# A change to a kernel

A Trainium2 kernel in Tile for eight cores. Each change is traced through the code before it is run; then its result is given, and at the end why.

## The inputs

From the reference program:

~~~python
kernel_name = 'mk_macaron_d2_jaxref_r8_66591e'
~~~

The reference program's inputs, by name, type and shape, before any split over the cores:

~~~text
L0_attn_x: bfloat16 [2, 1024, 128]
L0_attn_Wq: bfloat16 [1024, 128]
L0_attn_Wk: bfloat16 [1024, 128]
L0_attn_Wv: bfloat16 [1024, 128]
L0_attn_Wo: bfloat16 [128, 1024]
L0_ffn_weight: bfloat16 [128, 128]
L0_ffn_bias: bfloat16 [128]
L0_ffn_delta_w: bfloat16 [128, 4]
L0_ffn_delta_act: bfloat16 [1]
L1_attn_W_qkv: bfloat16 [128, 384]
L1_attn_b_qkv: bfloat16 [384]
L1_attn_W_proj: bfloat16 [128, 128]
L1_attn_b_proj: bfloat16 [128]
L1_ffn_gate_w: bfloat16 [16, 128]
L1_ffn_Wg: bfloat16 [16, 512, 128]
L1_ffn_Wu: bfloat16 [16, 512, 128]
L1_ffn_Wd: bfloat16 [16, 128, 512]
L1_ffn_Sg: bfloat16 [256, 128]
L1_ffn_Su: bfloat16 [256, 128]
L1_ffn_Sd: bfloat16 [128, 256]
~~~

## The kernel

This version passes the check below. Parts that the changes do not touch are left out, as marked.

~~~python
import math
import ml_dtypes
import numpy as np
import concourse.bass as bass
from concourse import mybir
ALU = mybir.AluOpType
ACT = mybir.ActivationFunctionType
AX = mybir.AxisListType
F32 = mybir.dt.float32
BF16 = mybir.dt.bfloat16
F16 = mybir.dt.float16
F32R = mybir.dt.float32r
I32 = mybir.dt.int32
LN2 = math.log(2.0)
CORES = [list(range(8))]
SHIFTS = [25, 20, 15, 10, 5]
def input_shard_spec():
    c8 = ("core_a", "core_b", "hbm")
    return {
        "L0_attn_x": (None, c8, None),
        "L0_attn_Wq": (c8, None),
        "L0_attn_Wk": (c8, None),
        "L0_attn_Wv": (c8, None),
        "L0_attn_Wo": (None, c8),
        "L1_ffn_Wg": (c8, None, None),
        "L1_ffn_Wu": (c8, None, None),
        "L1_ffn_Wd": (c8, None, None),
    }
def _bf(a):
    return np.asarray(a, np.float32).astype(ml_dtypes.bfloat16)
def _split3(v):
    v = np.asarray(v, np.float64)
    out = []
    for _ in range(3):
        p = np.asarray(v).astype(np.float16).astype(np.float64)
        out.append(p)
        v = v - p
    return out
BF_COLS = {}
F_COLS = {}
def _pack(parts, cols):
    off = 0
    mats = []
    for name, m in parts:
        full = np.zeros((128, m.shape[1]), np.float64)
        full[: m.shape[0]] = m
        cols[name] = (off, m.shape[0], m.shape[1])
        off += m.shape[1]
        mats.append(full)
    return np.concatenate(mats, 1)
def _tables():
    k = np.arange(128)
    ident = np.eye(128)
    tri = (k[None, :] >= k[:, None]).astype(float)
    strict = (k[:, None] < k[None, :]).astype(float)
# ... lines 56 to 65 left out
    blk1 = (thr[:, None] // 64 == np.arange(2)[None]).astype(float)
    blk2 = ((thr[:, None] // 32 == np.arange(4)[None]) & (thr[:, None] % 32 < 8)).astype(float)
    tri65 = np.concatenate([prefix.astype(float), np.ones((1, 64))], 0)
    iota = np.tile(np.arange(256)[None], (128, 1))
    e_of, thr_of, ch_of = k // 64, (k % 64) // 2, k % 2
    rows = np.arange(96) % 32
# ... lines 72 to 78 left out
    bf = _pack(
        [
            ("ident", ident),
            ("tri", tri),
            ("strict", strict),
            ("negi", -1024.0 * ident),
# ... lines 85 to 118 left out
    qc = np.zeros((8, 128, 1024))
# ... lines 120 to 137 left out
class Kern:
    def __init__(self, tc, ins, outs):
        self.tc, self.nc, self.ins, self.outs = tc, tc.nc, ins, outs
    def bf(self, name):
        o, r, w = BF_COLS[name]
        return self.cbf[0:r, o : o + w]
    def f(self, name):
        o, r, w = F_COLS[name]
        return self.cf[0:r, o : o + w]
    def gather(self, dst, src):
        with self.tc.collective(replica_groups=CORES, shared_outs=[dst[:]], sems=1) as cc:
            (recv,) = cc.sems
            cc.remote_dma_broadcast_einops(dst[:], src[:], remote_sem=recv, repeat="R p f -> S p R f")
            cc.wait_inc(recv, 16, acquire=[dst[:]])
    def alltoall(self, dst, src):
        with self.tc.collective(replica_groups=CORES, shared_outs=[dst[:]], sems=1) as cc:
            (recv,) = cc.sems
            cc.remote_dma_broadcast_einops(dst[:], src[:], remote_sem=recv, rearrange="R p S f -> S p R f")
            cc.wait_inc(recv, 16, acquire=[dst[:]])
    def setup(self):
        nc, C, ins = self.nc, self.C, self.ins
        self.x = self.W.tile([128, 2, 128], F32, name="x0", tag="x0", bufs=1)
        self.xin = C.tile([128, 2, 128], BF16, name="xin")
        nc.sync.dma_start(out=self.xin[:], in_=ins["L0_attn_x"][:, :, :].rearrange("t p d -> p t d"))
        small = C.tile([128, 8], BF16, name="small")
# ... lines 163 to 165 left out
        self.wq0 = C.tile([128, 128], BF16, name="wq0")
        nc.sync.dma_start(out=self.wq0[:], in_=ins["L0_ffn_weight"][:, :])
        self.cf = C.tile([128, self.tb_f.shape[1]], F32, name="cf")
        self.cbf = C.tile([128, self.tb_bf.shape[1]], BF16, name="cbf")
        nc.sync.dma_start(out=self.cf[:, 0:162], in_=self.tb_f[:, 0:162])
        nc.sync.dma_start(out=self.cbf[:], in_=self.tb_bf[:, :])
        self.bias0 = C.tile([1, 128], BF16, name="bias0")
        nc.scalar.dma_start(out=self.bias0[:], in_=ins["L0_ffn_bias"][None, :])
        nc.vector.tensor_copy(out=self.x[:], in_=self.xin[:])
        self.id16 = C.tile([128, 128], F16, name="id16")
        nc.vector.tensor_copy(out=self.id16[:], in_=self.bf("ident"))
        self.rawa = C.tile([128, 4, 128], BF16, name="rawa")
        for i, w in enumerate(("Wq", "Wk", "Wv", "Wo")):
            nc.sync.dma_start(out=self.rawa[:, i, :], in_=ins["L0_attn_" + w][:, :])
    def setup_late(self):
        nc, C, ins = self.nc, self.C, self.ins
        raw = self.W.tile([128, 16, 2, 256], BF16, name="rawm", tag="sel", bufs=1)
# ... lines 183 to 188 left out
        raws = C.tile([128, 3, 2, 128], BF16, name="raws")
# ... lines 190 to 192 left out
        rawg = C.tile([16, 128], BF16, name="rawg")
# ... lines 194 to 197 left out
        self.ints = C.tile([128, self.tb_i.shape[1]], I32, name="ints")
        nc.sync.dma_start(out=self.ints[:], in_=self.tb_i[:, :])
        pid = nc.sync.partition_id()
        self.al = C.tile([128, 2304], F16, name="al")
# ... lines 202 to 204 left out
        self.wpad = C.tile([128, 2, 2, 32], BF16, name="wpad")
        nc.gpsimd.memset(self.wpad[:], 0.0)
        self.bcol = C.tile([128, 2], BF16, name="bcol")
# ... lines 208 to 216 left out
        self.wv2 = C.tile([128, 16], BF16, name="wv2")
        nc.sync.dma_start(out=self.wv2[:], in_=wqkv[:, bass.ds(pid * 16 + 256, 16)])
        self.bv2 = C.tile([128, 16], BF16, name="bv2")
        nc.sync.dma_start(out=self.bv2[:], in_=bqkv[bass.ds(pid * 16 + 256, 16)][None, :].to_broadcast([128, 16]))
        self.wproj = C.tile([128, 128], BF16, name="wproj")
        nc.sync.dma_start(out=self.wproj[:], in_=ins["L1_attn_W_proj"][:, :])
        self.bproj = C.tile([1, 128], BF16, name="bproj")
        nc.sync.dma_start(out=self.bproj[:], in_=ins["L1_attn_b_proj"][None, :])
    def prep_moe_weights(self):
        nc, C = self.nc, self.C
        ident = self.bf("ident")
        self.wT = C.tile([128, 2, 3, 512], BF16, name="wT")
        for e in range(2):
            for i in range(3):
                ps = self.P.tile([128, 4, 128], BF16, name="pst", tag="t")
                for t in range(4):
                    nc.tensor.transpose(ps[:, t, :], self.raw[:, e, i, t, :], ident)
                nc.vector.tensor_copy(out=self.wT[:, e, i, :], in_=ps[:].rearrange("p a b -> p (a b)"))
        self.sT = C.tile([128, 3, 2, 128], BF16, name="sT")
        for i in range(3):
            ps = self.P.tile([128, 2, 128], BF16, name="pst2", tag="t")
            for t in range(2):
                nc.tensor.transpose(ps[:, t, :], self.raws[:, i, t, :], ident)
            nc.vector.tensor_copy(out=self.sT[:, i], in_=ps[:])
        self.gT = C.tile([128, 16], BF16, name="gT")
        ps = self.P.tile([128, 16], BF16, name="pst3", tag="t")
        nc.tensor.transpose(ps[:], self.rawg[:], ident[0:16, 0:16])
        nc.vector.tensor_copy(out=self.gT[:], in_=ps[:])
    def layernorm(self, x, out):
        nc, W = self.nc, self.W
        nt = x.shape[1]
        st = W.tile([128, nt, 6], F32, name="st", tag=f"st{nt}", bufs=2)
        mv = W.tile([128, nt, 2], F32, name="mv", tag=f"mv{nt}", bufs=2)
# ... lines 250 to 252 left out
        rs = W.tile([128, 2, nt], F32, name="rs", tag=f"rs{nt}", bufs=2)
# ... lines 254 to 260 left out
    def transpose_split(self, xn, dst, t):
        nc = self.nc
        ps = self.P.tile([128, 128], F32, name="psts", tag="t")
        nc.tensor.transpose(ps[:], xn, self.f("identf"))
        nc.scalar.copy(out=dst[:, 0, t, :], in_=ps[:])
        nc.vector.tensor_tensor(out=dst[:, 1, t, :], in0=ps[:], in1=dst[:, 0, t, :], op=ALU.subtract)
    def quant(self, x, nb, out, inv_mul, scale_mul, tag):
        nc, W = self.nc, self.W
        def t(shape, dt, n):
            return W.tile(shape, dt, name=tag + n, tag="q" + n + str(nb), bufs=2)
# ... lines 271 to 278 left out
        nc.vector.reciprocal(out=inv[:], in_=p2[:])
        def mul(o, a, m):
            if isinstance(m, float) or m.shape[1] == 1:
                nc.vector.tensor_scalar(out=o, in0=a, scalar1=m, scalar2=None, op0=ALU.mult)
            else:
                nc.vector.tensor_tensor(out=o, in0=a, in1=m, op=ALU.mult)
        mul(inv[:], inv[:], inv_mul)
        sc = t([128, nb], F32, "sc")
# ... lines 287 to 299 left out
    def prep_qffn(self):
        nc, C = self.nc, self.C
        th = C.tile([128, 5], F32, name="th")
        nc.scalar.activation(out=th[:], in_=self.small[:, 0:5], func=ACT.Tanh, scale=4.0)
        dp = C.tile([128, 5], F32, name="dp")
        nc.scalar.activation(out=dp[:], in_=th[:], func=ACT.Exp, scale=0.5 * LN2)
        dm = C.tile([128, 5], F32, name="dm")
# ... lines 307 to 309 left out
        ws = C.tile([128, 5], F32, name="ws")
# ... lines 311 to 313 left out
        wf = C.tile([128, 4, 32], F32, name="wf")
        nc.vector.tensor_copy(out=wf[:].rearrange("p a b -> p (a b)"), in_=self.wq0[:])
        wq = C.tile([128, 4, 32], F32, name="wqq")
        self.quant(wf[:], 4, wq[:], dm[:, 0:4], ws[:, 0:4], "w")
        ps = self.P.tile([128, 128], F32, name="pswq", tag="t")
        nc.tensor.transpose(ps[:], wq[:].rearrange("p a b -> p (a b)"), self.f("identf"))
        self.wqT = C.tile([128, 2, 128], BF16, name="wqT")
        nc.vector.tensor_copy(out=self.wqT[:, 0, :], in_=ps[:])
        nc.vector.tensor_tensor(out=self.wqT[:, 1, :], in0=ps[:], in1=self.wqT[:, 0, :], op=ALU.subtract)
        self.hbias = C.tile([1, 128], BF16, name="hbias")
        nc.vector.tensor_scalar(out=self.hbias[:], in0=self.bias0[:], scalar1=0.5, scalar2=None, op0=ALU.mult)
    def qffn(self, x, out):
        nc, W = self.nc, self.W
        nt = x.shape[1]
        nb = 4 * nt
        xn = W.tile([128, nt, 128], F32, name="xnq", tag=f"xnq{nt}", bufs=2)
        self.layernorm(x, xn)
        y = W.tile([128, nt, 128], BF16, name="yq", tag=f"yq{nt}", bufs=2)
        self.quant(
            xn[:].rearrange("p t (b i) -> p (t b) i", i=32), nb, y[:].rearrange("p t (b i) -> p (t b) i", i=32),
            self.ainv, 0.25, "a",
        )
        ps = self.P.tile([128, nt, 128], BF16, name="pstr", tag="t")
        for t in range(nt):
            nc.tensor.transpose(ps[:, t, :], y[:, t, :], self.bf("ident"))
        yT = W.tile([128, nt, 128], BF16, name="yT", tag=f"yT{nt}", bufs=2)
        nc.scalar.copy(out=yT[:], in_=ps[:])
        ps = self.P.tile([128, nt, 128], F32, name="psf", tag="t")
        for t in range(nt):
            for i in range(2):
                nc.tensor.matmul(ps[:, t, :], yT[:, t, :], self.wqT[:, i, :], start=(i == 0), stop=False)
            nc.tensor.matmul(ps[:, t, :], self.bf("ones")[0:1, :], self.hbias[:], start=False, stop=True)
        nc.vector.tensor_tensor(out=out, in0=ps[:], in1=x, op=ALU.add)
    def prep_attn1(self):
        nc, C = self.nc, self.C
        ps = self.P.tile([128, 3, 128], BF16, name="psw", tag="t")
        for i in range(3):
            nc.tensor.transpose(ps[:, i, :], self.rawa[:, i, :], self.bf("ident"))
        self.waT = C.tile([128, 3, 128], BF16, name="waT")
        nc.vector.tensor_copy(out=self.waT[:], in_=ps[:])
        self.wo = C.tile([65, 2, 129], BF16, name="wo")
        nc.gpsimd.memset(self.wo[:], 0.0)
        nc.gpsimd.memset(self.wo[64:65, :, 128:129], 1.0)
        ps = self.P.tile([64, 2, 128], BF16, name="pswo", tag="t")
        for h in range(2):
            nc.tensor.transpose(ps[:, h, :], self.rawa[:, 3, 64 * h : 64 * h + 64], self.bf("ident"))
        nc.vector.tensor_copy(out=self.wo[0:64, :, 0:128], in_=ps[:])
        self.v1 = C.tile([128, 16, 2, 65], F32R, name="v1")
# ... lines 362 to 364 left out
    def attn1_qkv(self, x):
        nc, W, P = self.nc, self.W, self.P
        xn = W.tile([128, 2, 128], F32, name="xna", tag="xna", bufs=1)
        self.layernorm(x, xn)
        xT = W.tile([128, 2, 2, 128], F16, name="xTa", tag="xTa", bufs=1)
        for t in range(2):
            self.transpose_split(xn[:, t, :], xT, t)
        allT = W.tile([128, 8, 512], F16, name="allT", tag="allT", bufs=1)
        self.gather(allT, xT[:].rearrange("p h t d -> p (h t d)"))
        self.at = allT[:].rearrange("p r (h t d) -> p r h t d", h=2, t=2)
        qk = W.tile([128, 2, 2048], F32, name="qk1", tag="big", bufs=1)
        return qk[:, 0, :], qk[:, 1, :]
    def attn1_proj(self, b, qT, kT):
        nc, P, at = self.nc, self.P, self.at
        for c in range(2):
            ps = P.tile([128, 2, 512], F32, name="psqk", tag="mm")
            for i in (1, 0):
                for hl in range(2):
                    nc.tensor.matmul(
                        ps[:, i, :], self.waT[:, i, :], at[:, 4 * c : 4 * c + 4, hl, b, :],
                        start=(hl == 0), stop=(hl == 1),
                    )
            lo = 1024 * b + 512 * c
            if b == 0:
                nc.scalar.copy(out=kT[:, lo : lo + 512], in_=ps[:, 1])
            else:
                nc.vector.tensor_copy(out=kT[:, lo : lo + 512], in_=ps[:, 1])
            nc.vector.tensor_copy(out=qT[:, lo : lo + 512], in_=ps[:, 0])
            ps = P.tile([128, 4, 2, 64], F32, name="psv", tag="t")
            for t in range(4):
                for hl in range(2):
                    nc.tensor.matmul(
                        ps[:, t].rearrange("p a b -> p (a b)"), at[:, 4 * c + t, hl, b, :], self.waT[:, 2, :],
                        start=(hl == 0), stop=(hl == 1),
                    )
            dst = self.v1[:, 8 * b + 4 * c : 8 * b + 4 * c + 4, :, 0:64]
            if b == 0:
                nc.scalar.copy(out=dst, in_=ps[:])
            else:
                nc.vector.tensor_copy(out=dst, in_=ps[:])
    def attn1_finish(self, send, x, out):
        nc, W = self.nc, self.W
        recv = W.tile([128, 8, 128], F32, name="recv", tag="arecv", bufs=2)
        self.alltoall(recv, send)
        sm = W.tile([128, 128], F32, name="asum", tag="asum", bufs=2)
        nc.vector.tensor_reduce(out=sm[:], in_=recv[:].rearrange("p r d -> p d r"), axis=AX.X, op=ALU.add)
        nc.vector.tensor_tensor(out=out[:, 0, :], in0=sm[:], in1=x[:, 0, :], op=ALU.add)
    def attn1_units(self, b, qc, qT, kT):
        nc, W, P = self.nc, self.W, self.P
        q0 = 512 * qc
        units = [[(kb, q0, 512, 0)] for kb in range(4 * qc)]
        d = 4 * qc
        units += [
            [(d, q0, 512, 0)],
            [(d + 1, q0 + 128, 384, 0), (d + 3, q0 + 384, 128, 384)],
            [(d + 2, q0 + 256, 256, 0)],
        ]
        last = d + 2
        acc = [P.tile([65, 512], F32, name=f"acc{h}", tag="o") for h in range(2)]
        for segs in units:
            n = sum(s[2] for s in segs)
            ps = P.tile([128, 2, 512], F32, name="pss", tag="mm")
            for kb, qs, w, off in segs:
                for h in range(2):
                    nc.tensor.matmul(
                        ps[:, h, off : off + w],
                        kT[64 * h : 64 * h + 64, 1024 * b + 128 * kb : 1024 * b + 128 * kb + 128],
                        qT[64 * h : 64 * h + 64, 1024 * b + qs : 1024 * b + qs + w],
                        start=True, stop=True,
                    )
            th = W.tile([128, 2, 512], F32, name="tanh", tag="tanh", bufs=2)
            nc.scalar.activation(out=th[:, :, 0:n], in_=ps[:, :, 0:n], func=ACT.Tanh, scale=1.0 / 400.0)
            pr = W.tile([128, 2, 512], F32R, name="pr", tag="pr", bufs=4)
            nc.scalar.activation(out=pr[:, :, 0:n], in_=th[:, :, 0:n], func=ACT.Exp, scale=50.0)
            for kb, qs, w, off in segs:
                if kb * 128 == qs:
                    for h, eng in ((0, nc.vector), (1, nc.gpsimd)):
                        eng.tensor_tensor(
                            out=pr[:, h, off : off + 128], in0=pr[:, h, off : off + 128], in1=self.bf("tri"),
                            op=ALU.mult,
                        )
            for kb, qs, w, off in segs:
                for h in range(2):
                    nc.tensor.matmul(
                        acc[h][:, qs - q0 : qs - q0 + w], self.v1[:, 8 * b + kb, h, :], pr[:, h, off : off + w],
                        start=(kb == 0), stop=(kb == last), skip_group_check=True,
                    )
        return acc
    def attn1_tail(self, qc, acc, send, last):
        nc, W, P = self.nc, self.W, self.P
        hi = W.tile([65, 2, 512], BF16, name="ohi", tag="ohi", bufs=2)
        lo = W.tile([65, 2, 512], BF16, name="olo", tag="olo", bufs=2)
        for h in range(2):
            if last:
                nc.scalar.copy(out=hi[:, h, :], in_=acc[h][:])
            else:
                nc.vector.tensor_copy(out=hi[:, h, :], in_=acc[h][:])
            nc.vector.tensor_tensor(out=lo[:, h, :], in0=acc[h][:], in1=hi[:, h, :], op=ALU.subtract)
        for j in range(4):
            pw = P.tile([128, 2, 129], F32, name="pwo", tag="t")
            for h in range(2):
                for i, src in enumerate((hi, lo)):
                    nc.tensor.matmul(
                        pw[:, h, :], src[:, h, 128 * j : 128 * j + 128], self.wo[:, h, :],
                        start=(i == 0), stop=(i == 1), skip_group_check=True,
                    )
            rc = W.tile([128, 2, 1], F32, name="rc", tag="rc", bufs=2)
            nc.vector.reciprocal(out=rc[:], in_=pw[:, :, 128:129])
            tmp = W.tile([128, 128], F32, name="wtmp", tag="wtmp", bufs=2)
            if last:
                nc.scalar.mul(out=tmp[:], in_=pw[:, 0, 0:128], mul=rc[:, 0])
            else:
                nc.vector.tensor_scalar(
                    out=tmp[:], in0=pw[:, 0, 0:128], scalar1=rc[:, 0], scalar2=None, op0=ALU.mult
                )
            nc.vector.scalar_tensor_tensor(
                out=send[:, 4 * qc + j, :], in0=pw[:, 1, 0:128], scalar=rc[:, 1], in1=tmp[:],
                op0=ALU.mult, op1=ALU.add,
            )
    def attn2_qkv(self, x):
        nc, W, P = self.nc, self.W, self.P
        xn = W.tile([128, 2, 128], F32, name="xna2", tag="xna", bufs=1)
        self.layernorm(x, xn)
        pst = P.tile([128, 2, 128], F32, name="pst2a", tag="t")
        xT = W.tile([128, 256], F16, name="xTa2", tag="xTa2", bufs=1)
        for t in range(2):
            nc.tensor.transpose(pst[:, t, :], xn[:, t, :], self.f("identf"))
        nc.vector.tensor_copy(out=xT[:], in_=pst[:].rearrange("p a b -> p (a b)"))
        allT = W.tile([128, 8, 256], F16, name="allT2", tag="allT", bufs=1)
        self.gather(allT, xT)
        at = allT[:].rearrange("p r (t d) -> p r t d", t=2)
        qk = []
        for i in range(2):
            ps = P.tile([128, 2, 512], F32, name="psqk2", tag="mm")
            for c in range(2):
                for g in range(4):
                    nc.tensor.matmul(
                        ps[32 * g : 32 * g + 32, c, :], self.wpad[:, i, g % 2, :],
                        at[:, 4 * c : 4 * c + 4, g // 2, :], start=True, stop=True, tile_position=(0, 32 * g),
                    )
            t = W.tile([128, 1024], F16, name=f"qk2{i}", tag=f"qk2{i}", bufs=1)
            nc.vector.scalar_tensor_tensor(
                out=t[:], in0=ps[:].rearrange("p a b -> p (a b)"), scalar=self.bcol[:, i : i + 1],
                in1=self.al[:, 1024 * i : 1024 * i + 1024], op0=ALU.add, op1=ALU.add,
            )
            qk.append(t)
        qT, kT = qk
        v2 = W.tile([128, 16, 2, 9], F16, name="v2", tag="v2", bufs=1)
        nc.gpsimd.memset(v2[:, :, :, 8:9], 1.0)
        pv = P.tile([128, 16, 2, 8], F32, name="psv2", tag="t")
        for t in range(16):
            nc.tensor.matmul(
                pv[:, t].rearrange("p a b -> p (a b)"), at[:, t % 8, t // 8, :], self.wv2[:],
                start=True, stop=True,
            )
        for h in range(2):
            nc.vector.tensor_tensor(
                out=v2[:, :, h, 0:8], in0=pv[:, :, h, :],
                in1=self.bv2[:, 8 * h : 8 * h + 8].unsqueeze(1).to_broadcast([128, 16, 8]), op=ALU.add,
            )
        return qT, kT, v2
    def attn2_batch(self, b, qT, kT, v2, x, out):
        nc, W, P = self.nc, self.W, self.P
        eh = self.al[:, 2048:2304].rearrange("p (h t) -> p h t", h=2)
        send = W.tile([128, 8, 2, 8], F16, name="send2", tag="send2", bufs=2)
        for qc in range(2):
            acc = P.tile([128, 4, 2, 9], F32, name="acc2", tag="o")
            first = True
            for sb in range(8):
                ps = P.tile([128, 2, 512], F32, name="pss2", tag="mm")
                cut = min(max(128 * (sb + 1) - 512 * qc, 0), 512)
                for lo, hi, rows in ((0, cut, 8), (cut, 512, 14)):
                    if hi <= lo:
                        continue
                    for h in range(2):
                        g = 32 * (2 * b + h)
                        nc.tensor.matmul(
                            ps[:, h, lo:hi], kT[g : g + rows, 128 * sb : 128 * sb + 128],
                            qT[g : g + rows, 512 * qc + lo : 512 * qc + hi], start=True, stop=True,
                            tile_position=(g, 0),
                        )
                pr = W.tile([128, 2, 512], BF16, name="pr2", tag="pr2", bufs=3)
                nc.scalar.activation(out=pr[:], in_=ps[:], func=ACT.Exp, scale=1.0 / math.sqrt(8.0))
                if sb // 4 == qc:
                    o = 128 * (sb % 4)
                    nc.vector.tensor_tensor(
                        out=pr[:, :, o : o + 128], in0=pr[:, :, o : o + 128], in1=eh, op=ALU.mult
                    )
                for qt in range(4):
                    for h in range(2):
                        nc.tensor.matmul(
                            acc[:, qt, h, :], pr[:, h, 128 * qt : 128 * qt + 128], v2[:, 8 * b + sb, h, :],
                            start=first, stop=(sb == 7), skip_group_check=True,
                        )
                        first = False
            rc = W.tile([128, 4, 2, 1], F32, name="rc2", tag="rc2", bufs=2)
            nc.vector.reciprocal(out=rc[:], in_=acc[:, :, :, 8:9])
            nc.vector.tensor_tensor(
                out=send[:, 4 * qc : 4 * qc + 4], in0=acc[:, :, :, 0:8],
                in1=rc[:].to_broadcast([128, 4, 2, 8]), op=ALU.mult,
            )
        recv = W.tile([128, 8, 16], F16, name="recv2", tag="recv2", bufs=2)
        self.alltoall(recv, send[:].rearrange("p s h d -> p s (h d)"))
        pt = P.tile([128, 128], F16, name="pty", tag="t")
        nc.tensor.transpose(pt[:], recv[:].rearrange("p r f -> p (r f)"), self.id16[:])
        yT = W.tile([128, 128], F16, name="yT2", tag="yT2", bufs=2)
        nc.vector.tensor_copy(out=yT[:], in_=pt[:])
        ps = P.tile([128, 128], F32, name="psy", tag="t")
        nc.tensor.matmul(ps[:], yT[:], self.wproj[:], start=True, stop=False)
        nc.tensor.matmul(ps[:], self.bf("ones")[0:1, :], self.bproj[:], start=False, stop=True)
        nc.vector.tensor_tensor(out=out[:, 0, :], in0=ps[:], in1=x[:, 0, :], op=ALU.add)
    def moe(self, x, out):
        nc, W, P = self.nc, self.W, self.P
        ident = self.bf("ident")
        ones = self.bf("ones")
        xn = W.tile([128, 2, 128], F32, name="xnm", tag="xna", bufs=1)
        self.layernorm(x, xn)
        xs = W.tile([128, 256], F16, name="xsm", tag="xsm", bufs=1)
        nc.gpsimd.tensor_copy(out=xs[:], in_=xn[:].rearrange("p t d -> p (t d)"))
        xall = W.tile([128, 8, 256], F16, name="xall", tag="xall", bufs=1)
        self.gather(xall, xs)
        xT2 = W.tile([128, 2, 2, 128], F16, name="xTm", tag="xTa", bufs=1)
# ... lines 587 to 589 left out
        pl = P.tile([128, 2, 16], F32, name="pl", tag="t")
# ... lines 591 to 593 left out
        mx = W.tile([128, 2, 1], F32, name="mx", tag="mx", bufs=2)
        nc.vector.tensor_reduce(out=mx[:], in_=pl[:], axis=AX.X, op=ALU.max)
        lg = W.tile([128, 2, 16], F32, name="lg", tag="lg", bufs=2)
# ... lines 597 to 599 left out
        nc.vector.reciprocal(out=mx[:], in_=mx[:])
        sc = W.tile([128, 8, 2, 2], F32, name="sc", tag="sc", bufs=2)
# ... lines 602 to 605 left out
        scol = W.tile([128, 8, 4], F32, name="scol", tag="scol", bufs=1)
        self.alltoall(scol, sc[:].rearrange("p s t e -> p s (t e)"))
        sflat = scol[:].rearrange("p r f -> p (r f)")
        s3p = W.tile([128, 3, 32], BF16, name="s3p", tag="s3p", bufs=1)
        res = W.tile([128, 32], F32, name="res", tag="res", bufs=1)
# ... lines 611 to 614 left out
        pt = P.tile([96, 128], BF16, name="ptr", tag="t")
        nc.tensor.transpose(pt[:], s3p[:].rearrange("p a b -> p (a b)"), ident)
        sT = W.tile([96, 128], BF16, name="srt", tag="srt", bufs=1)
        nc.vector.tensor_copy(out=sT[:], in_=pt[:])
        pr = P.tile([128, 2, 512], F32, name="prow", tag="mm")
# ... lines 620 to 624 left out
        rows = W.tile([128, 2, 512], F32, name="rows", tag="rows", bufs=1)
# ... lines 626 to 631 left out
        junk = W.tile([128, 1024], BF16, name="junk", tag="junk", bufs=1)
        for r in range(nr + 1):
            last = r == nr
            cnt = W.tile([128, 2], F16, name="cnt", tag="cnt", bufs=2)
# ... lines 636 to 646 left out
            pc = P.tile([128, 64], F32, name="pc", tag="t")
# ... lines 648 to 654 left out
            fl = W.tile([128, 64], F32, name="fl", tag="fl", bufs=2)
# ... lines 656 to 659 left out
            base = W.tile([128, 1], F32, name="base", tag="base", bufs=2)
            nc.vector.tensor_reduce(out=base[:], in_=fl[:], axis=AX.X, op=ALU.max)
            bi = base[:].bitcast(I32)
            if r < nr - 1:
                ncand = W.tile([128, 1], I32, name="ncand", tag="ncand", bufs=2)
                nc.vector.tensor_tensor(out=ncand[:], in0=own[:, r + 1 : r + 2], in1=bi, op=ALU.bitwise_or)
                ncrow = W.tile([128, 64], I32, name="ncrow", tag="ncrow", bufs=2)
# ... lines 667 to 670 left out
            elif r < nr:
                ulp = W.tile([128, 1], I32, name="ulp", tag="ulp", bufs=2)
                nc.vector.tensor_scalar(out=ulp[:], in0=bi, scalar1=0x7F800000, scalar2=None, op0=ALU.bitwise_and)
                uf = ulp[:].bitcast(F32)
                ncand = W.tile([128, 1], F32, name="ncandf", tag="ncandf", bufs=2)
# ... lines 676 to 678 left out
                ncrow = W.tile([128, 64], F32, name="ncrowf", tag="ncrowf", bufs=2)
# ... lines 680 to 683 left out
        prhs = W.tile([128, 2], F32, name="prhs", tag="prhs", bufs=2)
        nc.vector.tensor_scalar(out=prhs[:], in0=self.f("pick"), scalar1=base[:], scalar2=None, op0=ALU.mult)
        pth = P.tile([128, 2], F32, name="pth", tag="t")
        nc.tensor.matmul(pth[:], self.f("onesf"), prhs[:], start=True, stop=True)
        thr = W.tile([128, 2], F32, name="thr", tag="thr", bufs=2)
# ... lines 689 to 691 left out
        mk = W.tile([128, 2, 16, 2], BF16, name="mk", tag="mk", bufs=1)
# ... lines 693 to 695 left out
        ptot = P.tile([64, 1], F32, name="ptot", tag="t")
# ... lines 697 to 699 left out
        ppos = P.tile([128, 64], F32, name="ppos", tag="t")
        nc.tensor.matmul(ppos[:], self.bf("strict"), mkf, start=True, stop=False)
        nc.tensor.matmul(ppos[:], self.bf("negi"), mkf, start=False, stop=False)
        nc.tensor.matmul(ppos[:], totb[:], self.bf("tri65"), start=False, stop=True)
        pos = W.tile([128, 32], F32, name="pos", tag="pos", bufs=1)
# ... lines 705 to 707 left out
        posb = W.tile([128, 16, 2], BF16, name="posb", tag="posb", bufs=1)
        nc.vector.tensor_copy(out=posb[:].rearrange("p t e -> p (t e)"), in_=pos[:])
        sbf = W.tile([128, 32], F16, name="sbf", tag="sbf", bufs=1)
        nc.vector.tensor_copy(out=sbf[:], in_=sflat)
        sel = W.tile([128, 16, 2, 256], BF16, name="sel", tag="sel", bufs=1)
        pg = P.tile([128, 512], F32, name="pg", tag="o")
# ... lines 714 to 724 left out
        xg = W.tile([128, 512], F16, name="xg", tag="xg", bufs=1)
        nc.scalar.copy(out=xg[:, 0:256], in_=pg[:, 0:256])
        nc.vector.tensor_copy(out=xg[:, 256:512], in_=pg[:, 256:512])
        selT = W.tile([128, 4, 2048], BF16, name="selT", tag="big", bufs=1)
        prow = W.tile([128, 2048], BF16, name="posrow", tag="allT", bufs=1)
        for q in range(4):
            pp = P.tile([128, 4, 128], F32, name="pp", tag="t")
# ... lines 732 to 743 left out
        psh = P.tile([128, 2, 2, 256], F32, name="psh", tag="mm")
# ... lines 745 to 747 left out
        sg = W.tile([128, 2, 256], F16, name="sg", tag="sg", bufs=1)
        nc.scalar.activation(out=sg[:], in_=psh[:, 0], func=ACT.Gelu)
        sh = W.tile([128, 2, 256], F16, name="sh", tag="sh", bufs=1)
        nc.vector.tensor_tensor(out=sh[:], in0=psh[:, 1], in1=sg[:], op=ALU.mult)
        hT = W.tile([128, 2, 4, 256], F16, name="hT", tag="hT", bufs=1)
        for e in range(2):
            pgu = []
            for i in range(2):
                ps = P.tile([128, 4, 256], F32, name=f"pgu{i}", tag="mm")
# ... lines 757 to 762 left out
            ge = W.tile([128, 4, 256], F16, name="ge", tag="ge", bufs=2)
            nc.scalar.activation(out=ge[:], in_=pgu[0][:], func=ACT.Gelu)
            nc.vector.tensor_tensor(out=hT[:, e], in0=pgu[1][:], in1=ge[:], op=ALU.mult)
        pw = P.tile([128, 4], F32, name="pw", tag="t")
# ... lines 767 to 774 left out
        wcol = W.tile([128, 4], F32, name="wcol", tag="wcol", bufs=1)
        nc.vector.tensor_copy(out=wcol[:], in_=pw[:])
        po = P.tile([128, 4, 128], F32, name="po", tag="o")
# ... lines 778 to 785 left out
        eo = W.tile([128, 4, 128], F16, name="eo", tag="eo", bufs=1)
# ... lines 787 to 789 left out
        msend = W.tile([128, 8, 256], F16, name="msend", tag="send", bufs=1)
        for q in range(4):
            ps = P.tile([128, 4, 128], F32, name="psc", tag="t")
# ... lines 793 to 804 left out
        recv = W.tile([128, 8, 256], F16, name="mrecv", tag="recv", bufs=1)
        self.alltoall(recv, msend)
        pf = P.tile([128, 2, 128], F32, name="pf", tag="o")
# ... lines 808 to 822 left out
    def finish(self, x):
        nc, W = self.nc, self.W
        xb = W.tile([128, 256], BF16, name="xb", tag="xb", bufs=1)
        nc.vector.tensor_copy(out=xb[:], in_=x.rearrange("p t d -> p (t d)"))
        every = W.tile([128, 8, 256], BF16, name="every", tag="recv", bufs=1)
        self.gather(every, xb)
        ev = every[:].rearrange("p r (t d) -> p r t d", t=2)
        for t, eng in ((0, nc.sync), (1, nc.scalar)):
            eng.dma_start(out=self.outs[0][t].rearrange("(r p) d -> p r d", p=128), in_=ev[:, :, t, :])
    def debug(self, name, x):
        if "dbg_" + name in self.ins:
            self.nc.sync.dma_start(out=self.ins["dbg_" + name][:, :], in_=x)
    def run(self):
        tc, nc = self.tc, self.nc
        bf, f, ints = _tables()
# ... lines 838 to 841 left out
        with (
            tc.tile_pool(name="const", bufs=1) as self.C,
            tc.tile_pool(name="work", bufs=2) as self.W,
            tc.tile_pool(name="psum", bufs=2, space=bass.MemoryType.PSUM) as self.P,
        ):
            self.setup()
            self.setup_late()
            self.totb = self.C.tile([65, 128], BF16, name="totb")
            nc.gpsimd.memset(self.totb[64:65, :], 1024.0)
            self.prep_qffn()
            newx = lambda n: self.W.tile([128, 2, 128], F32, name=n, tag=n, bufs=1)
# ... lines 853 to 857 left out
            qT, kT = self.attn1_qkv(x1[:])
            x2, x3 = newx("x2"), newx("x3")
            self.prep_moe_weights()
            self.attn1_proj(0, qT, kT)
            sends = [self.W.tile([128, 8, 128], F32, name="send", tag="asend", bufs=2) for _ in range(2)]
            for b in range(2):
                one = slice(b, b + 1)
                for qc in range(2):
                    acc = self.attn1_units(b, qc, qT, kT)
                    if (b, qc) == (0, 0):
                        self.attn1_proj(1, qT, kT)
                    self.attn1_tail(qc, acc, sends[b], (b, qc) == (1, 1))
                    if (b, qc) == (1, 0):
                        self.qffn(x2[:, 0:1], x3[:, 0:1])
                self.attn1_finish(sends[b], x1[:, one], x2[:, one])
            self.qffn(x2[:, 1:2], x3[:, 1:2])
            dbg("x2", x2)
            dbg("x3", x3)
            x4 = newx("x4")
            self.moe(x3[:], x4[:])
            dbg("x4", x4)
            x5 = newx("x5")
            qT, kT, v2 = self.attn2_qkv(x4[:])
            for b in range(2):
                self.attn2_batch(b, qT, kT, v2, x4[:, b : b + 1], x5[:, b : b + 1])
            dbg("x5", x5)
            x6 = newx("x6")
            self.moe(x5[:], x6[:])
            self.finish(x6[:])
def kernel(tc, ins, outs):
    Kern(tc, ins, outs).run()
~~~

## The check

Each version is built for the chip and then run in the instruction-level simulator with its race detector on. The run must end, and the outputs must be finite and agree with the reference within bounds. A version can fail by a data race, a semaphore race, a deadlock, NaN or inf, wrong values, a read of memory that it has not written, or a refusal by the build. The simulator fills memory that was never written with NaN and refuses most reads of bytes that still belong to an earlier tile. Tile gives a tile its slot at its first write; tiles of one tag take their slots in the order in which the code first writes them, while other ready work may be reordered; a deadlock over slots is found when the kernel is built.

## Change 1, to the kernel above

~~~diff
--- before.py
+++ after.py
@@ -409,7 +409,7 @@
         sm = W.tile([128, 128], F32, name="asum", tag="asum", bufs=2)
         nc.vector.tensor_reduce(out=sm[:], in_=recv[:].rearrange("p r d -> p d r"), axis=AX.X, op=ALU.add)
         nc.vector.tensor_tensor(out=out[:, 0, :], in0=sm[:], in1=x[:, 0, :], op=ALU.add)
-    def attn1_units(self, b, qc, qT, kT):
+    def attn1_units(self, b, qc, qT, kT, hook=None):
         nc, W, P = self.nc, self.W, self.P
         q0 = 512 * qc
         units = [[(kb, q0, 512, 0)] for kb in range(4 * qc)]
@@ -421,8 +421,7 @@
         ]
         last = d + 2
         acc = [P.tile([65, 512], F32, name=f"acc{h}", tag="o") for h in range(2)]
-        for segs in units:
-            n = sum(s[2] for s in segs)
+        def scores(segs):
             ps = P.tile([128, 2, 512], F32, name="pss", tag="mm")
             for kb, qs, w, off in segs:
                 for h in range(2):
@@ -432,10 +431,17 @@
                         qT[64 * h : 64 * h + 64, 1024 * b + qs : 1024 * b + qs + w],
                         start=True, stop=True,
                     )
+            return ps
+        ps = scores(units[0])
+        for i, segs in enumerate(units):
+            n = sum(s[2] for s in segs)
+            nxt = scores(units[i + 1]) if i + 1 < len(units) else None
             th = W.tile([128, 2, 512], F32, name="tanh", tag="tanh", bufs=2)
             nc.scalar.activation(out=th[:, :, 0:n], in_=ps[:, :, 0:n], func=ACT.Tanh, scale=1.0 / 400.0)
             pr = W.tile([128, 2, 512], F32R, name="pr", tag="pr", bufs=4)
             nc.scalar.activation(out=pr[:, :, 0:n], in_=th[:, :, 0:n], func=ACT.Exp, scale=50.0)
+            if i == 0 and hook is not None:
+                hook()
             for kb, qs, w, off in segs:
                 if kb * 128 == qs:
                     for h, eng in ((0, nc.vector), (1, nc.gpsimd)):
@@ -449,7 +455,80 @@
                         acc[h][:, qs - q0 : qs - q0 + w], self.v1[:, 8 * b + kb, h, :], pr[:, h, off : off + w],
                         start=(kb == 0), stop=(kb == last), skip_group_check=True,
                     )
+            ps = nxt
         return acc
+    def attn1_true_max(self, b, qT, kT, send):
+        nc, W, P = self.nc, self.W, self.P
+        for qt in range(8):
+            n = 128 * (qt + 1)
+            hi = W.tile([65, 2, 512], BF16, name="fhi", tag="ohi", bufs=2)
+            lo = W.tile([65, 2, 512], BF16, name="flo", tag="olo", bufs=2)
+            for h in range(2):
+                hs = slice(64 * h, 64 * h + 64)
+                th = W.tile([128, 1024], F32, name="fth", tag="tanh", bufs=2)
+                for c in range(0, n, 512):
+                    w = min(512, n - c)
+                    ps = P.tile([128, 512], F32, name="fps", tag="t")
+                    nc.tensor.matmul(
+                        ps[:, 0:w], qT[hs, 1024 * b + 128 * qt : 1024 * b + 128 * qt + 128],
+                        kT[hs, 1024 * b + c : 1024 * b + c + w], start=True, stop=True,
+                    )
+                    nc.scalar.activation(out=th[:, c : c + w], in_=ps[:, 0:w], func=ACT.Tanh, scale=1.0 / 400.0)
+                nc.vector.scalar_tensor_tensor(
+                    out=th[:, n - 128 : n], in0=self.bf("strict"), scalar=-1e4, in1=th[:, n - 128 : n],
+                    op0=ALU.mult, op1=ALU.add,
+                )
+                nm = W.tile([128, 1], F32, name="fnm", tag="fnm", bufs=2)
+                nc.vector.tensor_reduce(out=nm[:], in_=th[:, 0:n], axis=AX.X, op=ALU.max)
+                nc.vector.tensor_scalar(out=nm[:], in0=nm[:], scalar1=-50.0, scalar2=None, op0=ALU.mult)
+                nc.scalar.activation(out=th[:, 0:n], in_=th[:, 0:n], func=ACT.Exp, scale=50.0, bias=nm[:])
+                pT = W.tile([128, 2, 512], F32R, name="fpT", tag="pr", bufs=4)
+                for c in range(0, n, 512):
+                    w = min(512, n - c)
+                    pt = P.tile([128, 512], F32, name="fpt", tag="t")
+                    for k in range(0, w, 128):
+                        nc.tensor.transpose(pt[:, k : k + 128], th[:, c + k : c + k + 128], self.f("identf"))
+                    nc.vector.tensor_copy(out=pT[:, c // 512, 0:w], in_=pt[:, 0:w])
+                acc = P.tile([65, 128], F32, name="facc", tag="t")
+                for kb in range(qt + 1):
+                    nc.tensor.matmul(
+                        acc[:], self.v1[:, 8 * b + kb, h, :], pT[:, kb // 4, 128 * (kb % 4) : 128 * (kb % 4) + 128],
+                        start=(kb == 0), stop=(kb == qt),
+                    )
+                nc.vector.tensor_copy(out=hi[:, h, 0:128], in_=acc[:])
+                nc.vector.tensor_tensor(out=lo[:, h, 0:128], in0=acc[:], in1=hi[:, h, 0:128], op=ALU.subtract)
+            self.attn1_wo(hi, lo, 0, send[:, qt, :], False)
+    def norm_flag(self, q, k, n, blk, limit):
+        nc, W, P = self.nc, self.W, self.P
+        g = blk.shape[1]
+        mxs = W.tile([128, 2, 4], F32, name="nmx", tag="nmx", bufs=1)
+        nc.gpsimd.memset(mxs[:], 0.0)
+        for i, src in enumerate((q, k)):
+            for c in range(n // 512):
+                sq = W.tile([128, 512], BF16, name="nsq", tag="nsq", bufs=2)
+                v = src[:, 512 * c : 512 * c + 512]
+                nc.gpsimd.tensor_tensor(out=sq[:], in0=v, in1=v, op=ALU.mult)
+                ps = P.tile([128, 4, g], F32, name="nps", tag="t")
+                for j in range(4):
+                    nc.tensor.matmul(ps[:, j, :], sq[:, 128 * j : 128 * j + 128], blk, start=True, stop=True)
+                nc.vector.tensor_reduce(
+                    out=mxs[:, i, c : c + 1], in_=ps[:].rearrange("p a b -> p (a b)"), axis=AX.X, op=ALU.max
+                )
+        m1 = W.tile([128, 2], F32, name="nm1", tag="nm1", bufs=1)
+        nc.vector.tensor_reduce(out=m1[:], in_=mxs[:], axis=AX.X, op=ALU.max)
+        pt = P.tile([2, 128], F32, name="npt", tag="t")
+        nc.tensor.transpose(pt[:], m1[:], self.f("identf"))
+        m2 = W.tile([2, 1], F32, name="nm2", tag="nm2", bufs=1)
+        nc.vector.tensor_reduce(out=m2[:], in_=pt[:], axis=AX.X, op=ALU.max)
+        pt = P.tile([1, 2], F32, name="npt2", tag="t")
+        nc.tensor.matmul(pt[:], m2[:], self.f("identf")[0:2, 0:2], start=True, stop=True)
+        m3 = W.tile([1, 2], F32, name="nm3", tag="nm3", bufs=1)
+        nc.vector.tensor_copy(out=m3[:], in_=pt[:])
+        flag = W.tile([1, 1], I32, name="nflag", tag="nflag", bufs=1)
+        nc.vector.tensor_scalar(
+            out=flag[:], in0=m3[:, 0:1], scalar1=m3[:, 1:2], scalar2=limit * limit, op0=ALU.mult, op1=ALU.is_ge
+        )
+        return nc.values_load(flag[0:1, 0:1], min_val=0, max_val=1)
     def attn1_tail(self, qc, acc, send, last):
         nc, W, P = self.nc, self.W, self.P
         hi = W.tile([65, 2, 512], BF16, name="ohi", tag="ohi", bufs=2)
@@ -461,26 +540,29 @@
                 nc.vector.tensor_copy(out=hi[:, h, :], in_=acc[h][:])
             nc.vector.tensor_tensor(out=lo[:, h, :], in0=acc[h][:], in1=hi[:, h, :], op=ALU.subtract)
         for j in range(4):
-            pw = P.tile([128, 2, 129], F32, name="pwo", tag="t")
-            for h in range(2):
-                for i, src in enumerate((hi, lo)):
-                    nc.tensor.matmul(
-                        pw[:, h, :], src[:, h, 128 * j : 128 * j + 128], self.wo[:, h, :],
-                        start=(i == 0), stop=(i == 1), skip_group_check=True,
-                    )
-            rc = W.tile([128, 2, 1], F32, name="rc", tag="rc", bufs=2)
-            nc.vector.reciprocal(out=rc[:], in_=pw[:, :, 128:129])
-            tmp = W.tile([128, 128], F32, name="wtmp", tag="wtmp", bufs=2)
-            if last:
-                nc.scalar.mul(out=tmp[:], in_=pw[:, 0, 0:128], mul=rc[:, 0])
-            else:
-                nc.vector.tensor_scalar(
-                    out=tmp[:], in0=pw[:, 0, 0:128], scalar1=rc[:, 0], scalar2=None, op0=ALU.mult
+            self.attn1_wo(hi, lo, 128 * j, send[:, 4 * qc + j, :], last)
+    def attn1_wo(self, hi, lo, col, dst, last):
+        nc, W, P = self.nc, self.W, self.P
+        pw = P.tile([128, 2, 129], F32, name="pwo", tag="t")
+        for h in range(2):
+            for i, src in enumerate((hi, lo)):
+                nc.tensor.matmul(
+                    pw[:, h, :], src[:, h, col : col + 128], self.wo[:, h, :],
+                    start=(i == 0), stop=(i == 1), skip_group_check=True,
                 )
-            nc.vector.scalar_tensor_tensor(
-                out=send[:, 4 * qc + j, :], in0=pw[:, 1, 0:128], scalar=rc[:, 1], in1=tmp[:],
-                op0=ALU.mult, op1=ALU.add,
-            )
+        rc = W.tile([128, 2, 1], F32, name="rc", tag="rc", bufs=2)
+        nc.vector.reciprocal(out=rc[:], in_=pw[:, :, 128:129])
+        tmp = W.tile([128, 128], F32, name="wtmp", tag="wtmp", bufs=2)
+        if last:
+            nc.scalar.mul(out=tmp[:], in_=pw[:, 0, 0:128], mul=rc[:, 0])
+        else:
+            nc.vector.tensor_scalar(
+                out=tmp[:], in0=pw[:, 0, 0:128], scalar1=rc[:, 0], scalar2=None, op0=ALU.mult
+            )
+        nc.vector.scalar_tensor_tensor(
+            out=dst, in0=pw[:, 1, 0:128], scalar=rc[:, 1], in1=tmp[:],
+            op0=ALU.mult, op1=ALU.add,
+        )
     def attn2_qkv(self, x):
         nc, W, P = self.nc, self.W, self.P
         xn = W.tile([128, 2, 128], F32, name="xna2", tag="xna", bufs=1)
@@ -523,28 +605,34 @@
                 in1=self.bv2[:, 8 * h : 8 * h + 8].unsqueeze(1).to_broadcast([128, 16, 8]), op=ALU.add,
             )
         return qT, kT, v2
-    def attn2_batch(self, b, qT, kT, v2, x, out):
+    def attn2_units(self, b, qT, kT, v2, send, hook=None):
         nc, W, P = self.nc, self.W, self.P
         eh = self.al[:, 2048:2304].rearrange("p (h t) -> p h t", h=2)
-        send = W.tile([128, 8, 2, 8], F16, name="send2", tag="send2", bufs=2)
+        def scores(qc, sb):
+            ps = P.tile([128, 2, 512], F32, name="pss2", tag="mm")
+            cut = min(max(128 * (sb + 1) - 512 * qc, 0), 512)
+            for lo, hi, rows in ((0, cut, 8), (cut, 512, 14)):
+                if hi <= lo:
+                    continue
+                for h in range(2):
+                    g = 32 * (2 * b + h)
+                    nc.tensor.matmul(
+                        ps[:, h, lo:hi], kT[g : g + rows, 128 * sb : 128 * sb + 128],
+                        qT[g : g + rows, 512 * qc + lo : 512 * qc + hi], start=True, stop=True,
+                        tile_position=(g, 0),
+                    )
+            return ps
+        ps = scores(0, 0)
         for qc in range(2):
             acc = P.tile([128, 4, 2, 9], F32, name="acc2", tag="o")
             first = True
             for sb in range(8):
-                ps = P.tile([128, 2, 512], F32, name="pss2", tag="mm")
-                cut = min(max(128 * (sb + 1) - 512 * qc, 0), 512)
-                for lo, hi, rows in ((0, cut, 8), (cut, 512, 14)):
-                    if hi <= lo:
-                        continue
-                    for h in range(2):
-                        g = 32 * (2 * b + h)
-                        nc.tensor.matmul(
-                            ps[:, h, lo:hi], kT[g : g + rows, 128 * sb : 128 * sb + 128],
-                            qT[g : g + rows, 512 * qc + lo : 512 * qc + hi], start=True, stop=True,
-                            tile_position=(g, 0),
-                        )
+                nxt = scores(qc + (sb + 1) // 8, (sb + 1) % 8) if (qc, sb) != (1, 7) else None
                 pr = W.tile([128, 2, 512], BF16, name="pr2", tag="pr2", bufs=3)
                 nc.scalar.activation(out=pr[:], in_=ps[:], func=ACT.Exp, scale=1.0 / math.sqrt(8.0))
+                ps = nxt
+                if (qc, sb) == (0, 0) and hook is not None:
+                    hook()
                 if sb // 4 == qc:
                     o = 128 * (sb % 4)
                     nc.vector.tensor_tensor(
@@ -563,6 +651,49 @@
                 out=send[:, 4 * qc : 4 * qc + 4], in0=acc[:, :, :, 0:8],
                 in1=rc[:].to_broadcast([128, 4, 2, 8]), op=ALU.mult,
             )
+    def attn2_true_max(self, b, qT, kT, v2, send):
+        nc, W, P = self.nc, self.W, self.P
+        sc = 1.0 / math.sqrt(8.0)
+        for qt in range(8):
+            for h in range(2):
+                g = 32 * (2 * b + h)
+                th = W.tile([128, 2, 512], F32, name="fth2", tag="tanh", bufs=2)
+                for c in range(2):
+                    for rows in (8, 14):
+                        ps = P.tile([128, 512], F32, name="fps2", tag="t")
+                        nc.tensor.matmul(
+                            ps[:], qT[g : g + rows, 128 * qt : 128 * qt + 128],
+                            kT[g : g + rows, 512 * c : 512 * c + 512], start=True, stop=True, tile_position=(g, 0),
+                        )
+                        if rows == 8:
+                            nc.vector.tensor_copy(out=th[:, c, :], in_=ps[:])
+                        else:
+                            nc.vector.tensor_tensor(out=th[:, c, :], in0=ps[:], in1=th[:, c, :], op=ALU.min)
+                nm = W.tile([128, 1], F32, name="fnm2", tag="fnm", bufs=2)
+                nc.vector.tensor_reduce(out=nm[:], in_=th[:].rearrange("p a b -> p (a b)"), axis=AX.X, op=ALU.max)
+                nc.vector.tensor_scalar(out=nm[:], in0=nm[:], scalar1=-sc, scalar2=None, op0=ALU.mult)
+                pr = W.tile([128, 2, 512], BF16, name="fpr2", tag="fpr2", bufs=2)
+                nc.scalar.activation(out=pr[:], in_=th[:], func=ACT.Exp, scale=sc, bias=nm[:])
+                pt = P.tile([128, 8, 128], BF16, name="fpt2", tag="t")
+                for k in range(8):
+                    nc.tensor.transpose(
+                        pt[:, k, :], pr[:, k // 4, 128 * (k % 4) : 128 * (k % 4) + 128], self.bf("ident")
+                    )
+                pT = W.tile([128, 2, 512], BF16, name="fpT2", tag="fpr2", bufs=2)
+                nc.vector.tensor_copy(out=pT[:].rearrange("p a b -> p (a b)"), in_=pt[:].rearrange("p a b -> p (a b)"))
+                acc = P.tile([128, 9], F32, name="facc2", tag="t")
+                for k in range(8):
+                    nc.tensor.matmul(
+                        acc[:], pT[:, k // 4, 128 * (k % 4) : 128 * (k % 4) + 128], v2[:, 8 * b + k, h, :],
+                        start=(k == 0), stop=(k == 7),
+                    )
+                rc = W.tile([128, 1], F32, name="frc2", tag="frc2", bufs=2)
+                nc.vector.reciprocal(out=rc[:], in_=acc[:, 8:9])
+                nc.vector.tensor_scalar(
+                    out=send[:, qt, h, :], in0=acc[:, 0:8], scalar1=rc[:], scalar2=None, op0=ALU.mult
+                )
+    def attn2_finish(self, send, x, out):
+        nc, W, P = self.nc, self.W, self.P
         recv = W.tile([128, 8, 16], F16, name="recv2", tag="recv2", bufs=2)
         self.alltoall(recv, send[:].rearrange("p s h d -> p s (h d)"))
         pt = P.tile([128, 128], F16, name="pty", tag="t")
@@ -860,16 +991,23 @@
             self.prep_moe_weights()
             self.attn1_proj(0, qT, kT)
             sends = [self.W.tile([128, 8, 128], F32, name="send", tag="asend", bufs=2) for _ in range(2)]
-            for b in range(2):
+            def done(b):
                 one = slice(b, b + 1)
-                for qc in range(2):
-                    acc = self.attn1_units(b, qc, qT, kT)
-                    if (b, qc) == (0, 0):
-                        self.attn1_proj(1, qT, kT)
-                    self.attn1_tail(qc, acc, sends[b], (b, qc) == (1, 1))
-                    if (b, qc) == (1, 0):
-                        self.qffn(x2[:, 0:1], x3[:, 0:1])
+                with tc.If(self.unsafe > 0):
+                    self.attn1_true_max(b, qT, kT, sends[b])
                 self.attn1_finish(sends[b], x1[:, one], x2[:, one])
+            acc = self.attn1_units(0, 0, qT, kT)
+            self.attn1_proj(1, qT, kT)
+            self.attn1_tail(0, acc, sends[0], False)
+            acc = self.attn1_units(0, 1, qT, kT)
+            self.unsafe = self.norm_flag(qT, kT, 2048, self.bf("blk1"), 8 * 40.0)
+            self.attn1_tail(1, acc, sends[0], False)
+            acc = self.attn1_units(1, 0, qT, kT, lambda: done(0))
+            self.attn1_tail(0, acc, sends[1], False)
+            self.qffn(x2[:, 0:1], x3[:, 0:1])
+            acc = self.attn1_units(1, 1, qT, kT)
+            self.attn1_tail(1, acc, sends[1], True)
+            done(1)
             self.qffn(x2[:, 1:2], x3[:, 1:2])
             dbg("x2", x2)
             dbg("x3", x3)
@@ -878,8 +1016,16 @@
             dbg("x4", x4)
             x5 = newx("x5")
             qT, kT, v2 = self.attn2_qkv(x4[:])
-            for b in range(2):
-                self.attn2_batch(b, qT, kT, v2, x4[:, b : b + 1], x5[:, b : b + 1])
+            send2 = [self.W.tile([128, 8, 2, 8], F16, name="send2", tag="send2", bufs=2) for _ in range(2)]
+            def done2(b):
+                one = slice(b, b + 1)
+                with tc.If(self.unsafe2 > 0):
+                    self.attn2_true_max(b, qT, kT, v2, send2[b])
+                self.attn2_finish(send2[b], x4[:, one], x5[:, one])
+            self.attn2_units(0, qT, kT, v2, send2[0])
+            self.unsafe2 = self.norm_flag(qT, kT, 1024, self.bf("blk2"), math.sqrt(8.0) * 70.0)
+            self.attn2_units(1, qT, kT, v2, send2[1], lambda: done2(0))
+            done2(1)
             dbg("x5", x5)
             x6 = newx("x6")
             self.moe(x5[:], x6[:])
~~~

### Trace

1. Hunks in order.
   - `attn1_units` gains `hook`, issues `scores(units[i+1])` before the Tanh of unit i (tag "mm"), and calls the hook after the first Exp.
   - New `attn1_true_max` uses tags "ohi", "olo", "tanh", "pr", "fnm" and PSUM "t".
   - New `norm_flag` uses "nmx", "nsq", "nm1", "nm2", "nm3", "nflag" and PSUM "t", and ends in `values_load`.
   - `attn1_wo` is split out of `attn1_tail`.
   - `attn2_batch` becomes `attn2_units` (prefetching), `attn2_true_max` ("tanh", "fpr2", "fnm", "frc2", "t") and `attn2_finish`.
   - `run` reorders the calls and adds two guarded `done` closures.

2. PSUM total. "mm" is [128,2,512] F32, 4096 B, so 2 banks by 2 slots is 4. "o" is 1 bank by 2, and "t" is 1 by 2. The sum is 8 of 8. New "t" tiles: `fps` and `fpt` are 512 F32, 2048 B. `fpt2` is 8·128 BF16, 2048 B. `nps` is at most 4·4·4 = 64 B. `facc` is 512 B. No tag grows.

3. Can the prefetch starve "mm"? With b=0, qc=0 there are 3 units. `scores(u0)` takes slot A and `scores(u1)` takes B, then Tanh u0 reads A. On trip 1, `scores(u2)` needs A, whose only reader is Tanh u0, already issued. On trip 2 `nxt` is None. With qc=1 there are 7 units: on trip 3, `scores(u4)` needs the slot freed by Tanh u2. The needed reader always stands earlier in the code. The next user, `attn1_proj(1)`, follows the last Tanh. This closes.

4. Same question in `attn2_units`. `scores(0,0)` comes first. At (0,7) the index is `qc + 8 // 8 = 1`, `sb = 0`. At (1,7) there is none. `ps = nxt` follows the Exp that reads the old `ps`. `acc2` for qc=1 is written only after the qc=0 loop, on the other "o" slot. All 16 units are covered once each.

5. Is the hook placed while a needed slot is held? In `attn1_units(1,0)` the hook runs with pr of u0 live: its reader, `self.v1[:, 8 * b + kb, h, :], pr[:, h, off : off + w]`, comes after. `fpT` in the body has 8·2 = 16 tiles under tag "pr", `bufs=4`. One slot is held, three are free or freed by earlier matmuls. Each `fpT` is read by the `facc` matmuls of its own (qt, h) trip, so its slot returns inside the body. The scheduler takes slots from a free pool, so the held slot need not be the next one. A strict rotation would stop at the held slot; the free-pool rule passes over it.

6. Other tags at that hook. "tanh": th of u0 was read by the Exp before the hook, so it is free. "ohi"/"olo": the last users are in `attn1_tail(1, acc, sends[0], False)`, before. "t": two slots. In a trip, `fps`, `fpt`, `facc` and `pwo` are each read before the second-next one is written. "mm" is full (u0, u1), but the body takes none. "o": the acc pair of (1,0) is unwritten at the hook, and the pair of (0,1) was read by the tail. For these tags no wait leads forward past the If.

7. `done2(0)` inside `attn2_units(1, ...)`. `pr2` of unit 0 is live, but the body uses "fpr2". There `fpr2` and `fpT2` share 2 slots: the first is read by transposes, the second by `facc2`; the next trip's `fpr2` takes the slot freed by the transposes. `attn2_finish` uses "t", "recv2" and "yT2". Closed.

8. Unwritten reads in the guarded bodies. With qt=0, n=128: `th[:, 0:128]` is written by Tanh, and the mask covers `th[:, 0:128]`. `pT[:, 0, 0:128]` is written and kb=0 reads exactly that. With qt=4, n=640: c=0 has w=512, c=512 has w=128, and kb=4 reads `pT[:, 1, 0:128]`. With qt=7 all 1024 columns are filled. `hi` and `lo` get columns 0:128 for both h, and `attn1_wo(hi, lo, 0, ...)` reads `0:128`. Nothing is read beyond what was written.

9. `norm_flag`. For n=2048 there are 4 chunks per operand, for 1024 there are 2. `memset(mxs[:], 0.0)` covers the unused columns. GpSimd reads `v` in SBUF and writes `sq` in SBUF, so PSUM is not touched by it. `nps` is read by VectorE. The transpose of `m1` [128,2] gives [2,128]. `m2` [2,1] against identf[0:2,0:2] gives [1,2]. Each reduction has one PSUM input. `flag` is written before `values_load` reads it, with the dependency tracked.
   "blk1" and "blk2" are built in `_tables`. Their entries in `_pack` and the definition of `thr` are left out and cannot be confirmed.

10. Is q complete when measured? For attn1, `attn1_proj(0)` and `attn1_proj(1)` fill 2048 columns of qT and kT before `norm_flag(qT, kT, 2048, ...)`. For attn2, all 1024 columns come from one `scalar_tensor_tensor` per operand, on 128 partitions, since the four g groups fill 32 each. The non-score rows are multiplied by blk2's zeros; a finite F16 square fits BF16's range.

11. Values when the guard is false: the sends hold the ordinary result. `attn1_wo` keeps the arithmetic, with `dst` the same slice. `last` is True only for the final tail, as before. When the guard is true: rows of `th` are queries, and `strict` marks k > q, so `-1e4` removes the future. Subtracting the maximum cancels in the ratio taken by `attn1_wo`. In attn2, `min` of the 8-row and 14-row products stands in for the cut; the lines giving the extra six rows are left out, so its exactness is not settled here.

12. Can cores part ways? The flag is per core, since each core holds its own heads, but `self.alltoall` stands outside the `If` in both finishers. Every core therefore performs the same collectives in the same order. Tile orders the alltoall's reads after the body's writes to `sends[b]`.

13. Does `x2` arrive in time? `done(0)` writes `x2[:, 0:1]` in the hook; `self.qffn(x2[:, 0:1], ...)` follows after the tail of (1,0). `done(1)` precedes the second `qffn`. Correct.

14. Space growth: nsq 2 KiB, fpr2 4 KiB, the rest small, about 6.2 KiB. The total cannot be formed because constant widths are left out; the large printed tags ("big" 16, "sel" 16, "pr" 16, "tanh", "allT", "asend", "arecv" 8 each) leave much of the ≈208 KiB the Trainium skill gives as usable.

15. Weighing. No step reached a failure. The riskiest access is `fpT` on tag "pr" inside the If while pr of unit 0 is held. Remaining doubt lies in the table entries and in a register guard spanning two Ifs. The forecast is that the version passes.

Verdict before the run: it passes the check (chance of passing: 70 in 100).

### Result

The version passed the check.

## Why change 1 passed

A near version deadlocked:

~~~text
concourse.bass_interp.DeadlockException: Deadlock detected!
Tile fps_745 (needed by I-742, BassTileConditionalBlock from kernel.py::997) is waiting for a slot of tag 'mm' of pool 'psum' (bufs=2); only 1 of that tag's slots is held (by pss_733), but this control-flow block can't start until as many are free as its body uses.
If the tiles on a line above must be live at the same time, raise bufs= for their tag or give some of them another tag.
Core 0, ins I-1250, InstRemoteDMABroadcastHostgenTriggerAnt from kernel.py::155 deadlocked waiting for instruction I-1166, InstTensorScalarPtr from kernel.py::563 to complete in instruction I-1250
[cut]
~~~

From that version to this one:

~~~diff
--- before.py
+++ after.py
@@ -466,14 +466,13 @@
             for h in range(2):
                 hs = slice(64 * h, 64 * h + 64)
-                ps = P.tile([128, 2, 512], F32, name="fps", tag="mm")
-                pf = ps[:].rearrange("p a b -> p (a b)")
+                th = W.tile([128, 1024], F32, name="fth", tag="tanh", bufs=2)
                 for c in range(0, n, 512):
                     w = min(512, n - c)
-                    nc.tensor.matmul(
-                        pf[:, c : c + w], qT[hs, 1024 * b + 128 * qt : 1024 * b + 128 * qt + 128],
+                    ps = P.tile([128, 512], F32, name="fps", tag="t")
+                    nc.tensor.matmul(
+                        ps[:, 0:w], qT[hs, 1024 * b + 128 * qt : 1024 * b + 128 * qt + 128],
                         kT[hs, 1024 * b + c : 1024 * b + c + w], start=True, stop=True,
                     )
-                th = W.tile([128, 1024], F32, name="fth", tag="tanh", bufs=2)
-                nc.scalar.activation(out=th[:, 0:n], in_=pf[:, 0:n], func=ACT.Tanh, scale=1.0 / 400.0)
+                    nc.scalar.activation(out=th[:, c : c + w], in_=ps[:, 0:w], func=ACT.Tanh, scale=1.0 / 400.0)
                 nc.vector.scalar_tensor_tensor(
                     out=th[:, n - 128 : n], in0=self.bf("strict"), scalar=-1e4, in1=th[:, n - 128 : n],
@@ -491,5 +490,5 @@
                         nc.tensor.transpose(pt[:, k : k + 128], th[:, c + k : c + k + 128], self.f("identf"))
                     nc.vector.tensor_copy(out=pT[:, c // 512, 0:w], in_=pt[:, 0:w])
-                acc = P.tile([65, 128], F32, name="facc", tag="o")
+                acc = P.tile([65, 128], F32, name="facc", tag="t")
                 for kb in range(qt + 1):
                     nc.tensor.matmul(
@@ -659,20 +658,20 @@
             for h in range(2):
                 g = 32 * (2 * b + h)
-                pss = []
-                for rows in (8, 14):
-                    ps = P.tile([128, 2, 512], F32, name="fps2", tag="mm")
-                    for c in range(2):
+                th = W.tile([128, 2, 512], F32, name="fth2", tag="tanh", bufs=2)
+                for c in range(2):
+                    for rows in (8, 14):
+                        ps = P.tile([128, 512], F32, name="fps2", tag="t")
                         nc.tensor.matmul(
-                            ps[:, c, :], qT[g : g + rows, 128 * qt : 128 * qt + 128],
+                            ps[:], qT[g : g + rows, 128 * qt : 128 * qt + 128],
                             kT[g : g + rows, 512 * c : 512 * c + 512], start=True, stop=True, tile_position=(g, 0),
                         )
-                    pss.append(ps)
-                th = W.tile([128, 2, 512], F32, name="fth2", tag="tanh", bufs=2)
-                nc.vector.tensor_copy(out=th[:], in_=pss[0][:])
-                nc.vector.tensor_tensor(out=th[:], in0=pss[1][:], in1=th[:], op=ALU.min)
+                        if rows == 8:
+                            nc.vector.tensor_copy(out=th[:, c, :], in_=ps[:])
+                        else:
+                            nc.vector.tensor_tensor(out=th[:, c, :], in0=ps[:], in1=th[:, c, :], op=ALU.min)
                 nm = W.tile([128, 1], F32, name="fnm2", tag="fnm", bufs=2)
                 nc.vector.tensor_reduce(out=nm[:], in_=th[:].rearrange("p a b -> p (a b)"), axis=AX.X, op=ALU.max)
                 nc.vector.tensor_scalar(out=nm[:], in0=nm[:], scalar1=-sc, scalar2=None, op0=ALU.mult)
-                pr = W.tile([128, 2, 512], BF16, name="fpr2", tag="pr2", bufs=3)
+                pr = W.tile([128, 2, 512], BF16, name="fpr2", tag="fpr2", bufs=2)
                 nc.scalar.activation(out=pr[:], in_=th[:], func=ACT.Exp, scale=sc, bias=nm[:])
                 pt = P.tile([128, 8, 128], BF16, name="fpt2", tag="t")
@@ -681,7 +680,7 @@
                         pt[:, k, :], pr[:, k // 4, 128 * (k % 4) : 128 * (k % 4) + 128], self.bf("ident")
                     )
-                pT = W.tile([128, 2, 512], BF16, name="fpT2", tag="pr2", bufs=3)
+                pT = W.tile([128, 2, 512], BF16, name="fpT2", tag="fpr2", bufs=2)
                 nc.vector.tensor_copy(out=pT[:].rearrange("p a b -> p (a b)"), in_=pt[:].rearrange("p a b -> p (a b)"))
-                acc = P.tile([128, 9], F32, name="facc2", tag="o")
+                acc = P.tile([128, 9], F32, name="facc2", tag="t")
                 for k in range(8):
                     nc.tensor.matmul(
~~~

The weak place is the hook. `attn1_units(1, 0, qT, kT, lambda: done(0))` traces `with tc.If(self.unsafe > 0):` after `scores(units[1])` was issued and before unit 0's `acc` matmuls. At that point `pss` of unit 1 holds an "mm" slot that is read only by the Tanh traced after the block.

The message states the rule: a control-flow block "can't start until as many are free as its body uses". In the near version `fps` had `tag="mm"`. Its successive tiles make the body use both slots, while one was "held (by pss_733)". The message prints the wait of the block; that the release of `pss_733` sits behind the block is read from the code.

In the passing version `ps = P.tile([128, 512], F32, name="fps", tag="t")` and `facc` with `tag="t"` leave the bodies with no "mm" or "o" tile. Every "t" tile traced before the hook has its last reader before the hook, so both "t" slots can come free. `fps2`, `facc2` and the separate `tag="fpr2"` do the same for `done2(0)`, where `pr` of unit 0 holds a "pr2" slot. "mm" is the tag the message names; a block on "o" or "pr2" alone is not run.

On a chip. No chip run of this version is shown, and a pass in the simulator leaves that open.

The trace in hindsight. Step 6 decided it: the body takes no "mm" tile, and its "t" tiles are each read before the second-next one is written.

Step 5 reasons by single tiles, "three are free or freed", where the message's rule counts for the whole block. With one `pr` held, "pr" has 3 of 4 slots for the body. The code reads each `fpT` within its own trip, but how many slots Tile counts is not printed; the readers of unit 0's `pr`, though traced after the hook, do not depend on the block, so they may be reordered ahead of it and free the fourth slot.

Step 6 is false in ""mm" is full (u0, u1)": the Tanh that reads unit 0's tile is traced before the hook, and the message counts one slot held, by `pss_733`. Its conclusion stands, since the body takes no "mm" tile. Step 9 is also wrong that each reduction has a PSUM input: the one into `m1` reads `mxs` in SBUF, which does no harm.

Steps 9, 11 and 14 rested on left-out lines. The pass settles the build and space; whether the guarded bodies were entered is not shown.

To carry over. When a conditional block is traced into the middle of a prefetching loop, list the tiles held across it by readers traced after it that depend on the block, by data or by the order in which tiles of one tag take their slots (other readers may be reordered ahead of it), and check for each tag that the slots left free cover all that the block's body uses.
